# A change to a kernel

A Trainium2 kernel in raw Bass. Each change is traced through the code before it is run; then its result is given, and at the end why.

## The inputs

From the reference program:

~~~python
kernel_name = 'mk_decoder_postln_d1_seqx_r8_9a57c4'
~~~

The reference program's inputs, by name, type and shape:

~~~text
x: float32 [2, 256, 512]
ctx_4096: float32 [2, 512, 512]
L0_attn_ln_w: float32 [512]
L0_attn_ln_b: float32 [512]
L0_attn_Wq: float32 [512, 512]
L0_attn_Wk: float32 [128, 512]
L0_attn_Wv: float32 [128, 512]
L0_attn_Wo: float32 [512, 512]
L0_xattn_x1_scale: float32 [1]
L0_xattn_x1_zp: float32 [1]
L0_xattn_x2_scale: float32 [1]
L0_xattn_x2_zp: float32 [1]
L0_ffn_gate_qweight: int32 [64, 1376]
L0_ffn_gate_scales: float32 [4, 1376]
L0_ffn_gate_qzeros: int32 [4, 172]
L0_ffn_gate_g_idx: int32 [512]
L0_ffn_up_qweight: int32 [64, 1376]
L0_ffn_up_scales: float32 [4, 1376]
L0_ffn_up_qzeros: int32 [4, 172]
L0_ffn_up_g_idx: int32 [512]
L0_ffn_down_qweight: int32 [172, 512]
L0_ffn_down_scales: float32 [10, 512]
L0_ffn_down_qzeros: int32 [10, 64]
L0_ffn_down_g_idx: int32 [1376]
~~~

## The kernel

This version passes the check below. Parts that the changes do not touch are left out, as marked.

~~~python
from contextlib import ExitStack
import concourse.bass as bass
from concourse import mybir
F32, BF16, FP16, I32 = mybir.dt.float32, mybir.dt.bfloat16, mybir.dt.float16, mybir.dt.int32
ALU, ACT, AX = mybir.AluOpType, mybir.ActivationFunctionType, mybir.AxisListType
P = 128
B, S, D = 2, 256, 512
TILES = B * S // P
TPB = S // P
DC = D // P
HEADS, KV, DH = 32, 8, 16
REP = HEADS // KV
QB_BLOCKS, K_BLOCKS = HEADS // 2, KV // 2
QK = (HEADS + KV) * DH
CST_TRIG, CST_CODE, CST_SEL, CST_END = P, P + 2 * S, 4 * P + 2 * S, 4 * P + 2 * S + 2
WQ, WK, WV = 0, HEADS * DH, (HEADS + KV) * DH
WALL = (HEADS + 2 * KV) * DH
SET = 8
SETS = HEADS // SET
PAIRS = SET // 2
INTER = 1376
FC = -(-INTER // P)
GU, GD = D // P, INTER // P
MAGIC = 12582912.0
QB = 127.0
LN_EPS = 1e-5
ACT_MIN = 1e-5
PIECES = [(0, 512), (512, 512), (1024, INTER - 1024)]
def fwidth(j):
    return min(P, INTER - j * P)
def down_rows(j):
    if j < 8:
        return j, 8
    if j < 10:
        return 1024 + (j - 8), 2
    return 1280, 1
def gather_units():
    return [("gu", (m, c, p)) for p in range(len(PIECES)) for m in (1, 0) for c in range(DC)] + \
           [("down", j) for j in range(FC)]
def post_steps(b):
    return [(k, b) for k in ("attn_max", "attn_round", "attn_T", "attn_proj", "attn_ln", "ln_round", "ln_T",
                             "ctx_mm", "ctx_ln", "x2_T")]
SLOTS = B * SETS * PAIRS
MAX_LEAD = 8
SPLIT_END_AT = 4
CTX_REST_AT = 12
GU_SLOTS = 16
POST_FIRST, POST_END = 2, 8
DOWN_FIRST = 4
FFN_FIRST, FFN_EARLY = 8, 8
FILL = (1, 1, 0, 2, 1, 1, 1, 1, 1, 2)
DOWN_EARLY = 1
DOWN_CUTS = [(0, 4), (4, 8), (8, FC)]
def spread(steps, first, last):
    return [(first + n * (last - first) // len(steps), step) for n, step in enumerate(steps)]
def make_plan():
    ctx = [("ctx_op", (b, part, k)) for b in range(B) for part in range(2) for k in range(4)]
    plan = [("const", 0), ("wsum", 0), ("ln1_stats", 0), ("ln1", 0), ("trig", 0), ("xqT", 0), ("xqT", 1), ("indices", 0), ("wscale", 0),
            ("weights", 0), ("ln1_stats", 1), ("qkv", 0), ("v", 0), ("qkv", 1), ("v", 1), ("wosum", 0), ("ln1", 1),
            ("dup", 0), ("dup", 1), ("qkT", 0), ("qkT", 1), ("xqT", 2), ("xqT", 3), ("qkv", 2), ("v", 2), ("qkv", 3), ("v", 3),
            ("wo", 0)] + [("onehots", n) for n in range(3)] + ctx[:4] + [("dup", 2), ("dup", 3), ("qkT", 2), ("qkT", 3)] + ctx[4:8] + \
           [("scale_power", n) for n in range(3)] + [("split", 0), ("ints", 0)]
    ctx = ctx[8:]
    maxima = [("max", (s, q, pair)) for s in range(B * SETS) for q in range(TPB) for pair in range(PAIRS)]
    def max_steps(first, last):
        out = []
        for kind, (s, q, pair) in maxima[first:last]:
            out.append((kind, (s, q, pair)))
            if (q, pair) == (0, 0) and s >= 1:
                out.append(("maxT", s - 1))
            if pair == PAIRS - 1:
                out.append(("max_end", (s, q)))
        if first < len(maxima) <= last:
            out.append(("maxT", B * SETS - 1))
        return out
    extra = {z: [] for z in range(SLOTS + 1)}
    gather = gather_units()
    gu, down = gather[:6 * 4], gather[6 * 4:]
    half = SLOTS // B
    for z, step in spread(gu, 0, GU_SLOTS) + spread(post_steps(0), half + POST_FIRST, half + POST_END) + \
            spread(down, max(GU_SLOTS, half + DOWN_FIRST), SLOTS):
        extra[z].append(step)
    ffn = [("ffn", (0, j)) for j in range(FC)]
    for z, step in spread(ffn[:FFN_EARLY], half + FFN_FIRST, SLOTS):
        extra[z].append(step)
    ffn = ffn[FFN_EARLY:]
    lead = max_steps(0, 2 * MAX_LEAD)
    for n, step in enumerate(lead):
        plan += [step]
        if n == SPLIT_END_AT:
            plan += [("split_end", 0)]
        elif n == CTX_REST_AT:
            plan += ctx
    for z in range(SLOTS):
        ms = max_steps(2 * (z + MAX_LEAD), 2 * (z + MAX_LEAD) + 2)
        st, e, values = [("st", (z // 2, z % 2))], [x for x in extra[z] if x[0] != "ffn"], []
        if z % 2 == 0 and z >= 2:
            values += [("pv", z // 2 - 1)]
        if z % PAIRS == 1 and z > PAIRS:
            values += [("norm", z // PAIRS - 1)]
        inner = [x for x in extra[z] if x[0] == "ffn"]
        if inner:
            plan += inner + values + st + e[:1] + ms + e[1:]
        else:
            plan += ms[:1] + st + e[:1] + ms[1:] + values + e[1:]
        if z in (8, 9):
            plan += [("ctx_sum", z - 8)]
    plan += [("pv", SLOTS // 2 - 1), ("norm", B * SETS - 1)]
    post = post_steps(1)
    fill = ffn[:]
    for u in range(TPB):
        fill += [("down_mm", (0, u, c)) for c in range(3)] + [("down_out", (0, u))]
    for n, step in enumerate(post):
        plan += [step] + fill[:FILL[n]]
        fill = fill[FILL[n]:]
# ... lines 116 to 122 left out
    out, late = [], []
    for step in plan:
        if step[0] in ("gu", "down"):
            out += late + [("pre", step)]
            late = [step]
        elif step[0] in ("max", "norm", "attn_max", "attn_proj", "ctx_mm"):
            out += [step] + late
            late = []
        elif step[0] in ("st", "ffn", "down_mm"):
# ... lines 132 to 136 left out
def decoder_layer(nc, x, ctx, wT, woT, ln_w, ln_b, qscal, gidx, sc_all, zq_all, qg, qu, qd, cst, shifts, out):
    plan = make_plan()
    with ExitStack() as stack:
        def sb(name, shape, dt):
            return stack.enter_context(nc.sbuf_tensor(name, shape, dt))
        def sem(name):
            return stack.enter_context(nc.semaphore(name))
        state = sb("state", [P, TILES, D], F32)
        gb = sb("gb", [P, 2, D], F32)
        attn = gb
        tmp = sb("tmp", [P, TPB, 2, D], F32)
        region_a = sb("region_a", [P, FC * 2 * S], F32)
        w_raw = region_a[:, 0:DC * WALL].rearrange("p (c n) -> p c n", c=DC)
        wo_raw = region_a[:, DC * WALL:DC * (WALL + D)].rearrange("p (c n) -> p c n", c=DC)
        s_f32 = region_a[:, 0:INTER]
# ... lines 152 to 166 left out
        turn = down_rest[:, :, :].rearrange("p a n -> p (a n)")
        rot = [turn[:, n * QK:(n + 1) * QK] for n in range(2)]
        turned = [turn[:, (2 + n) * QK:(3 + n) * QK] for n in range(2)]
# ... lines 170 to 180 left out
        onehotT = w_up_flat[:, 3 * INTER - 19 * P // 2:3 * INTER].bitcast(BF16).rearrange("p (k r) -> p k r", k=19)
        ctx_raw = w_gu[:, 0, 0:3, :].rearrange("p c n -> p (c n)")[:, 0:B * DC * D].rearrange(
            "p (b c n) -> p b c n", b=B, c=DC)
        packed = [w_gu[:, m, DC - 1, :].bitcast(I32) for m in range(2)]
        packed_down = sb("packed_down", [P, 3, D], I32)
        nibbles = sb("nibbles", [P, 2, 512], I32)
        nib16 = sb("nib16", [P, 2, 512], BF16)
        s_rows = sb("s_rows", [P, INTER], BF16)
        z_rows = sb("z_rows", [P, INTER], BF16)
        trig = sb("trig", [P, TPB, 2 * DH], F32)
# ... lines 191 to 194 left out
        ident = sb("ident", [P, P], F32)
# ... lines 196 to 199 left out
        gixf = sb("gixf", [P, 3, 19], F32)
        shift = sb("shift", [P, DC + FC], I32)
        maxT = sb("maxT", [P, 4, S], FP16)
        small = sb("small", [P, 64], F32)
        stats = sb("stats", [P, TILES, 8], F32)
        mv = sb("mv", [P, TILES, 4], F32)
        rstd = sb("rstd", [P, TILES], F32)
        amax = sb("amax", [P, TPB, 4], F32)
        row_s = sb("row_s", [P, TILES, 4], F32)
# ... lines 209 to 214 left out
        rowcode = probs_flat[:, 2 * D:2 * D + 3 * P].rearrange("p (m r) -> p m r", m=3)
# ... lines 216 to 220 left out
        def w_halves(m, c, piece):
            n0, nn = PIECES[piece]
            both = w_gu[:, m, c, n0:n0 + nn].bitcast(FP16)
            return both[:, 0:nn], both[:, nn:2 * nn]
        def tmp16(u):
            return tmp[:, u, 0, 0:D // 2].bitcast(BF16)
        magic = small[:, 0:1]
        half_neg = small[:, 1:2]
        top, mid, unmagic = small[:, 2:3], small[:, 3:4], small[:, 36:37]
        row_sum = small[:, 37:41]
        inv_n = small[:, 4:8]
        wsum = small[:, 8:12]
        wmean = small[:, 12:16]
        wscale = small[:, 16:20]
# ... lines 235 to 244 left out
        st_bank = stack.enter_context(nc.psum_tensor("st_bank", [P, 4, 512], F32))
        dve_bank = [stack.enter_context(nc.psum_tensor(f"dve_bank{i}", [P, 512], F32)) for i in range(2)]
        pv_bank = stack.enter_context(nc.psum_tensor("pv_bank", [P, 512], F32))
        act_bank = stack.enter_context(nc.psum_tensor("act_bank", [P, 512], F32))
        in_x, in_w, in_wo = [sem(f"in_x{b}") for b in range(B)], sem("in_w"), sem("in_wo")
        in_gb, in_cst, in_s = sem("in_gb"), sem("in_cst"), sem("in_s")
        in_ctx, in_q, in_sc = [sem(f"in_ctx{b}") for b in range(B)], sem("in_q"), sem("in_sc")
        in_qd, in_trig = sem("in_qd"), sem("in_trig")
# ... lines 253 to 256 left out
        abank_full, abank_done = sem("abank_full"), sem("abank_done")
        wsum_ready, wscale_ready, w_scaled = sem("wsum_ready"), sem("wscale_ready"), sem("w_scaled")
        w_ready = sem("w_ready")
        const_ready = sem("const_ready")
        var_ready, rstd_ready = sem("var_ready"), sem("rstd_ready")
        norm_ready, scaled_ready = sem("norm_ready"), sem("scaled_ready")
        vscale_ready, fold_ready, gain_ready = sem("vscale_ready"), sem("fold_ready"), sem("gain_ready")
        rowq_ready = sem("rowq_ready")
# ... lines 265 to 267 left out
        wosum_ready, woscale_ready, wo_scaled, wo_ready = (sem(f"wo_{n}") for n in ("sum", "scale", "scaled", "ready"))
        ctx_step, ctx_ready = sem("ctx_step"), sem("ctx_ready")
# ... lines 270 to 275 left out
        onehotT_ready, srows_ready = sem("onehotT_ready"), sem("srows_ready")
# ... lines 277 to 286 left out
        units = gather_units()
        st_items, n = {}, 0
        for kind, i in plan:
# ... lines 290 to 293 left out
        for kind, i in plan:
# ... lines 295 to 301 left out
        def wait_taken(eng, item):
            eng.wait_ge(pair_free[item % 2], item // 2 + 1)
        def wait_exp(eng, n, part):
            wait_taken(eng, st_items["st", (n, part)])
        block = stack.enter_context(nc.Block())
        taken = {}
        n = 0
        for kind, i in plan:
# ... lines 310 to 313 left out
        def unit_size(unit):
            kind, i = unit
            return (P, PIECES[i[2]][1]) if kind == "gu" else (fwidth(i), D)
        class Ring:
            def __init__(self, slots):
                self.n, self.slots = 0, slots
            def fill(self, eng, free):
                if self.n >= self.slots:
                    eng.wait_ge(free, self.n - self.slots + 1)
                self.n += 1
                return (self.n - 1) % self.slots
            def take(self, eng, full):
                self.n += 1
                eng.wait_ge(full, self.n)
                return (self.n - 1) % self.slots
        class Pairs:
            def __init__(self):
                self.n = 0
            def fill(self, pe):
                if self.n >= 2:
                    pe.wait_ge(pair_free[self.n % 2], self.n // 2)
                self.n += 1
                return (self.n - 1) % 2
            def take(self, eng=None):
                self.n += 1
                if eng is not None:
                    eng.wait_ge(pair_full, self.n)
                return (self.n - 1) % 2
        @block.sync
        def _(sp):
            xt = x.rearrange("b (u p) d -> p (b u) d", p=P)
            sp.dma_start(state[:, 0:TPB, :], xt[:, 0:TPB, :]).then_inc(in_x[0], 16)
            sp.dma_start(gb[:, 0, :], ln_w.partition_broadcast(P)).then_inc(in_gb, 16)
            sp.dma_start(gb[:, 1, :], ln_b.partition_broadcast(P)).then_inc(in_gb, 16)
            sp.dma_start(ident[:, :], cst[:, 0:P]).then_inc(in_cst, 16)
            sp.dma_start(w_raw, wT).then_inc(in_w, 16)
            sp.dma_start(state[:, TPB:, :], xt[:, TPB:, :]).then_inc(in_x[1], 16)
            sp.dma_start(wo_raw, woT).then_inc(in_wo, 16)
            sp.dma_start(trig_rows, cst[0:DH, CST_TRIG:CST_CODE]).then_inc(in_trig, 16)
            sp.dma_start(scal[:, :], qscal).then_inc(in_s, 16)
            sp.dma_start(shift[:, :], shifts).then_inc(in_s, 16)
            sp.dma_start(gix[:, :], gidx).then_inc(in_s, 16)
            sp.dma_start(is_gu, cst[:, CST_SEL:CST_END]).then_inc(in_s, 16)
            sp.dma_start(zq[96:P, :], zq_all).then_inc(in_sc, 16)
            sp.dma_start(rowcode[:, :, :], cst[:, CST_CODE:CST_SEL]).then_inc(in_s, 16)
            for kind, i in plan:
                if kind == "weights":
                    for b in range(B):
                        sp.dma_start(ctx_raw[:, b, :, :], ctx[:, b, :, :]).then_inc(in_ctx[b], 16)
                if kind == "wo":
                    sp.wait_ge(wo_ready, 1)
                    sp.dma_start(s_f32[0:96, :], sc_all).then_inc(in_sc, 16)
                    sp.dma_start(packed[0], qg).then_inc(in_q, 16)
                    sp.dma_start(packed[1], qu).then_inc(in_q, 16)
                    sp.dma_start(packed_down[:, :, :], qd).then_inc(in_qd, 16)
                if kind == "down_out":
                    b, u = i
                    t = TPB * b + u
                    sp.wait_ge(out_ready, t + 1)
                    sp.dma_start(out.rearrange("b (u p) d -> p (b u) d", p=P)[:, t, :],
                                 state[:, t, :]).then_inc(stored, 16)
            sp.wait_ge(stored, 16 * TILES)
        @block.tensor
        def _(pe):
            ring, aring, pairs = Ring(2), Ring(1), Pairs()
            rows_done = [0]
            def transpose_rows(k, t=None):
                if t is None:
                    rows_done[0] += 1
                    pe.wait_ge(rowq_ready, rows_done[0])
                else:
                    pe.wait_ge(x1_cast, t + 1)
                aring.fill(pe, abank_done)
                dst = act_bank[:, 0:D // 2].bitcast(BF16)
                src = tmp16(k)
                for c in range(DC):
                    last = pe.transpose(dst[:, c * P:(c + 1) * P], src[:, c * P:(c + 1) * P], ident16[:, :])
                last.then_inc(abank_full, 1)
            for kind, i in plan:
                if kind == "wscale":
                    pe.wait_ge(wsum_ready, 3)
                    k = ring.fill(pe, bank_free)
                    pe.matmul(dve_bank[k][:, 0:3], ones[:, :], wsum[:, 0:3], start=True, stop=True).then_inc(bank_full, 1)
                if kind == "wo":
                    pe.wait_ge(wosum_ready, 1)
                    k = ring.fill(pe, bank_free)
                    pe.matmul(dve_bank[k][:, 0:1], ones[:, :], wsum[:, 3:4], start=True, stop=True).then_inc(bank_full, 1)
                if kind == "trig":
                    pe.wait_ge(in_cst, 16)
# ... lines 403 to 409 left out
                if kind == "xqT":
                    if i == 0:
                        pe.wait_ge(const_ready, 1)
                    transpose_rows(i % TPB)
                if kind == "qkv":
                    t = i
                    pe.wait_ge(w_ready, 1)
                    pe.wait_ge(abank_done, taken["xqT", t, t])
                    a = pairs.fill(pe)
                    for kc in range(DC):
# ... lines 420 to 534 left out
                if kind == "pv":
# ... lines 536 to 538 left out
                    if n == 0:
                        pe.wait_ge(abank_done, taken["v", TILES - 1, TILES - 1])
# ... lines 541 to 560 left out
                if kind == "attn_T":
                    for u in range(TPB):
                        transpose_rows(u)
                if kind == "attn_proj":
                    for u in range(TPB):
                        t = TPB * i + u
                        pe.wait_ge(wo_ready, 1)
                        pe.wait_ge(abank_done, taken["attn_T", i, u])
                        k = ring.fill(pe, bank_free)
                        for kc in range(DC):
# ... lines 571 to 573 left out
                if kind == "ln_T":
                    for u in range(TPB):
                        transpose_rows(u, TPB * i + u)
                if kind == "ctx_mm":
                    for u in range(TPB):
                        t = TPB * i + u
                        pe.wait_ge(abank_done, taken["ln_T", i, u])
                        k = ring.fill(pe, bank_free)
                        for kc in range(DC):
# ... lines 583 to 635 left out
        def _(act):
            aring, pairs = Ring(1), Pairs()
            rows_scaled = [0]
            def scale_rows(src):
                for u in range(TPB):
                    rows_scaled[0] += 1
                    act.wait_ge(norm_ready, rows_scaled[0])
                    act.activation(tmp[:, u, 1, :], src(u), ACT.Copy, scale=amax[:, u, 2:3]).then_inc(scaled_ready, 1)
            def evacuate_rows(t):
                aring.take(act, abank_full)
                act.activation(rowT[:, :, t * P:(t + 1) * P],
                               act_bank[:, 0:D // 2].bitcast(BF16).rearrange("p (c t) -> p c t", c=DC),
                               ACT.Copy).then_inc(abank_done, 1)
            def cast(n):
                kk, nn = unit_size(units[n])
                act.wait_ge(unpacked, n + 1)
                if n >= 2:
                    wait_taken(act, st_items[units[n - 2]])
                act.activation(nib16[0:kk, n % 2, 0:nn], nibbles[0:kk, n % 2, 0:nn], ACT.Copy).then_inc(nib_ready, 1)
            for kind, i in plan:
# ... lines 656 to 691 left out
                if kind == "v":
# ... lines 693 to 695 left out
                    act.activation(v_rows[:, i, :, 0:DH], act_bank[:, 0:P].rearrange("p (g d) -> p g d", g=KV),
                                   ACT.Copy, scale=row_s[:, i, 1:2]).then_inc(abank_done, 1)
                if kind == "ctx_op":
                    b, part, k = i
                    raw, quantised = (m[:, b, 2 * part:2 * part + 2, :] for m in (ctx_raw, ctx_q))
                    if k == 0:
                        act.wait_ge(in_ctx[b], 16)
                        act.wait_ge(const_ready, 2)
                    else:
                        act.wait_ge(ctx_step, 3 * (2 * b + part) + k)
                    if k == 0:
                        act.activation(raw, raw, ACT.Relu, scale=inv_s[:, 1:2], bias=scal[:, 3:4]).then_inc(ctx_step, 1)
                    if k == 1:
                        act.activation(raw, raw, ACT.Identity, bias=magic).then_inc(ctx_step, 1)
                    if k == 2:
                        act.activation(raw, raw, ACT.Relu, scale=-1.0, bias=top).then_inc(ctx_step, 1)
                    if k == 3:
                        act.activation(quantised, raw, ACT.Identity, scale=-1.0, bias=mid).then_inc(ctx_ready, 1)
                if kind == "onehots":
                    n0, n1 = 8 * i, min(19, 8 * i + 8)
                    aring.take(act, abank_full)
                    act.activation(onehot[:, n0:n1, :],
                                   act_bank[:, :].bitcast(BF16).rearrange("p (k r) -> p k r", r=P)[:, 0:n1 - n0, :],
                                   ACT.Copy).then_inc(abank_done, 1)
                if kind == "split":
                    act.wait_ge(in_sc, 32)
# ... lines 722 to 799 left out
        def _(pool):
            n = 0
            steps = [0]
            def done(ins):
                steps[0] += 1
                ins.then_inc(pool_step, 1)
                pool.wait_ge(pool_step, steps[0])
# ... lines 807 to 811 left out
            pool.wait_ge(const_ready, 1)
            for kind, i in plan:
# ... lines 814 to 829 left out
                if kind == "indices":
# ... lines 831 to 839 left out
                    for m, (c0, c1) in enumerate(((0, DC), (DC, 2 * DC), (2 * DC, 19))):
                        done(pool.tensor_tensor(onehotT[:, c0:c1, :], rowcode[:, m, :].unsqueeze(1).to_broadcast([P, c1 - c0, P]),
                                                f[:, 0, c0:c1].unsqueeze(2).to_broadcast([P, c1 - c0, P]), ALU.subtract))
                    done(pool.tensor_scalar(onehotT, onehotT, 0.0, None, ALU.is_equal))
                    pool.sem_inc(onehotT_ready, 1)
                    done(pool.memset(s_rows[96:P, :].bitcast(F32), 0.0))
                    done(pool.memset(z_rows[0:96, :].bitcast(F32), 0.0))
                if kind == "split":
                    pool.wait_ge(s_split, 2)
                    pool.tensor_tensor(s_rest[0:96, :], s_f32[0:96, :], s_part[0:96, :], ALU.subtract).then_inc(s_rest_ready, 1)
                    pool.wait_ge(s_rest_ready, 1)
                if kind == "ints":
# ... lines 852 to 864 left out
        def _(dve):
            ring = Ring(2)
            steps, lns, scaled = [0], [0], [0]
            def link(*instructions):
                for ins in instructions:
                    steps[0] += 1
                    ins.then_inc(dve_step, 1)
                dve.wait_ge(dve_step, steps[0])
            def statistics(tiles):
                link(*[dve.bn_stats(stats[:, t, 0:6], state[:, t, :]) for t in tiles])
                link(*[dve.bn_aggr(mv[:, t, 0:2], stats[:, t, 0:6]) for t in tiles])
                for t in tiles:
                    dve.tensor_scalar(mv[:, t, 2:3], mv[:, t, 1:2], LN_EPS, None, ALU.add).then_inc(var_ready, 1)
                lns[0] += len(tiles)
            def normalise(tiles):
                dve.wait_ge(rstd_ready, lns[0])
                link(*[dve.tensor_scalar(state[:, t, :], state[:, t, :], mv[:, t, 0:1], rstd[:, t:t + 1],
                                         ALU.subtract, ALU.mult) for t in tiles])
# ... lines 883 to 896 left out
            def row_scales(tiles):
                dve.wait_ge(abank_done, taken["trig", 0, 0])
                link(*[dve.tensor_tensor(row_s[:, t, 1:2], row_s[:, t, 0:1], wmean[:, 2:3], ALU.mult) for t in tiles],
                     *[dve.tensor_scalar(trig_s[:, t, :], trig[:, t % TPB, :], row_s[:, t, 0:1], qk_gain, ALU.mult, ALU.mult)
                       for t in tiles])
                dve.sem_inc(vscale_ready, 1)
            def quantise_rows(tiles, src):
                link(*[dve.tensor_reduce(amax[:, u, 0:1], src(u), AX.X, ALU.max, apply_absolute_value=True) for u in range(TPB)])
                link(*[dve.tensor_scalar(row_s[:, t, 0:1], amax[:, u, 0:1], ACT_MIN, 1.0 / QB, ALU.max, ALU.mult)
                       for u, t in enumerate(tiles)])
            for kind, i in plan:
                if kind == "const":
# ... lines 909 to 913 left out
                    dve.wait_ge(in_cst, 16)
# ... lines 915 to 919 left out
                    dve.sem_inc(const_ready, 1)
                if kind == "wscale":
                    k = ring.take(dve, bank_full)
                    link(dve.tensor_tensor(wmean[:, 0:3], dve_bank[k][:, 0:3], inv_n[:, 0:3], ALU.mult))
                    dve.tensor_scalar(wmean[:, 0:3], wmean[:, 0:3], 1e-5, None, ALU.max).then_inc(bank_free, 1)
                    dve.wait_ge(bank_free, ring.n)
                    dve.reciprocal(wscale[:, 0:3], wmean[:, 0:3]).then_inc(wscale_ready, 1)
                    dve.scalar_tensor_tensor(out=qk_fold, in0=wmean[:, 0:1], scalar=float(DH) ** -0.5, in1=wmean[:, 1:2],
                                             op0=ALU.mult, op1=ALU.mult).then_inc(fold_ready, 1)
                    dve.wait_ge(in_s, 80)
# ... lines 930 to 934 left out
                    dve.scalar_tensor_tensor(out=ss_off12, in0=ss_off1, scalar=float(D), in1=off2,
                                             op0=ALU.mult, op1=ALU.mult).then_inc(const_ready, 1)
                    dve.wait_ge(gain_ready, 1)
                    row_scales(range(TPB))
                if kind == "weights":
                    for n, (a, e) in enumerate(((WQ, WK), (WK, WV), (WV, WALL))):
                        dve.wait_ge(w_scaled, n + 1)
                        link(dve.tensor_scalar(w_q[:, :, a:e], w_raw[:, :, a:e], MAGIC, MAGIC, ALU.add, ALU.subtract))
                        last = dve.tensor_scalar(w_q[:, :, a:e], w_q[:, :, a:e], 1.0, -1.0, ALU.min, ALU.max)
                    last.then_inc(w_ready, 1)
                    dve.tensor_tensor(sel[:, :, :], ones[:, :].unsqueeze(1).to_broadcast([P, REP, P]),
                                      is_max.unsqueeze(2).to_broadcast([P, REP, P]), ALU.mult).then_inc(sel_ready, 1)
                if kind == "wo":
                    k = ring.take(dve, bank_full)
                    link(dve.tensor_tensor(wmean[:, 3:4], dve_bank[k][:, 0:1], inv_n[:, 3:4], ALU.mult))
                    dve.tensor_scalar(wmean[:, 3:4], wmean[:, 3:4], 1e-5, None, ALU.max).then_inc(bank_free, 1)
                    dve.wait_ge(bank_free, ring.n)
                    dve.reciprocal(wscale[:, 3:4], wmean[:, 3:4]).then_inc(woscale_ready, 1)
# ... lines 953 to 958 left out
                if kind == "ln1":
# ... lines 960 to 962 left out
                    if b >= 1:
                        dve.wait_ge(abank_done, taken["xqT", TPB * b - 1, TPB * b - 1])
                    link(*[dve.scalar_tensor_tensor(out=tmp[:, u, 1, :], in0=state[:, t, :], scalar=mv[:, t, 0:1],
                                                    in1=gb[:, 0, :], op0=ALU.subtract, op1=ALU.mult)
                           for u, t in enumerate(tiles)])
                    dve.wait_ge(rstd_ready, lns[0])
                    link(*[dve.scalar_tensor_tensor(out=tmp[:, u, 0, :], in0=tmp[:, u, 1, :], scalar=rstd[:, t:t + 1],
                                                    in1=gb[:, 1, :], op0=ALU.mult, op1=ALU.add) for u, t in enumerate(tiles)])
                    quantise_rows(tiles, lambda u: tmp[:, u, 0, :])
                    for u, t in enumerate(tiles):
                        link(dve.reciprocal(amax[:, u, 2:3], row_s[:, t, 0:1]))
                    link(*[dve.tensor_scalar(tmp[:, u, 1, :], tmp[:, u, 0, :], amax[:, u, 2:3], None, ALU.mult) for u in range(TPB)])
                    for u in range(TPB):
                        dve.tensor_scalar(tmp16(u), tmp[:, u, 1, :], MAGIC, MAGIC, ALU.add, ALU.subtract).then_inc(rowq_ready, 1)
# ... lines 977 to 1184 left out
def kernel(**inputs):
# ... lines 1186 to 1189 left out
    def pack(m):
        return np.ascontiguousarray(m.reshape(-1, P, m.shape[1]).transpose(1, 0, 2))
    part = np.arange(P)
# ... lines 1193 to 1226 left out
    qd = a["L0_ffn_down_qweight"]
    qd = np.ascontiguousarray(qd.reshape(INTER // 8, D // 8, 8).transpose(0, 2, 1)).reshape(INTER // 8, D)
# ... lines 1229 to 1247 left out
    args = [nc.dram_tensor(n, v.shape, mybir.dt.from_np(v.dtype), kind="ExternalInput").ap() for n, v in arrays.items()]
    out = nc.dram_tensor("out", (B, S, D), F32, kind="ExternalOutput").ap()
# ... lines 1250 to 1253 left out
~~~

## The check

Each version is built for the chip and then run in the instruction-level simulator with its race detector on. The run must end, and the outputs must be finite and agree with the reference within bounds. A version can fail by a data race, a semaphore race, a deadlock, NaN or inf, wrong values, a read of memory that it has not written, or a refusal by the build. The simulator fills memory that was never written with NaN and refuses most reads of bytes that still belong to an earlier tile. The race detector takes semaphore waits and drains, with what follows from them, as order. Queue order serves between TensorE's matmuls and transposes, except in the row-tile case below; on another engine it does not order a compute instruction's write after an earlier compute instruction's read, whatever the distance. It also counts as data races, when nothing orders them, two engines on one PSUM bank and 32-partition quadrant, reads included; two matmuls from different row tiles of one tiling mode into one bank and quadrant; and two Pool instructions in which different Q7 cores both read or both write the same 16 partitions, the cores being counted from each operand's start partition. A wait on an engine's compute instruction covers its earlier compute instructions. Most reads of SBUF or PSUM bytes last written under another tensor's name are refused, padding included.

## Change 1, to the kernel above

~~~diff
--- before.py
+++ after.py
@@ -40,77 +40,75 @@
 def post_steps(b):
     return [(k, b) for k in ("attn_max", "attn_round", "attn_T", "attn_proj", "attn_ln", "ln_round", "ln_T",
                              "ctx_mm", "ctx_ln", "x2_T")]
-SLOTS = B * SETS * PAIRS
+SLOTS = SETS * PAIRS
 MAX_LEAD = 8
-SPLIT_END_AT = 4
-CTX_REST_AT = 12
-GU_SLOTS = 16
-POST_FIRST, POST_END = 2, 8
-DOWN_FIRST = 4
-FFN_FIRST, FFN_EARLY = 8, 8
-FILL = (1, 1, 0, 2, 1, 1, 1, 1, 1, 2)
+GU_EARLY = 14
+FILL = (1, 1, 1, 1, 1, 1, 1, 1, 1, 2)
 DOWN_EARLY = 1
 DOWN_CUTS = [(0, 4), (4, 8), (8, FC)]
 def spread(steps, first, last):
     return [(first + n * (last - first) // len(steps), step) for n, step in enumerate(steps)]
-def make_plan():
-    ctx = [("ctx_op", (b, part, k)) for b in range(B) for part in range(2) for k in range(4)]
-    plan = [("const", 0), ("wsum", 0), ("ln1_stats", 0), ("ln1", 0), ("trig", 0), ("xqT", 0), ("xqT", 1), ("indices", 0), ("wscale", 0),
-            ("weights", 0), ("ln1_stats", 1), ("qkv", 0), ("v", 0), ("qkv", 1), ("v", 1), ("wosum", 0), ("ln1", 1),
-            ("dup", 0), ("dup", 1), ("qkT", 0), ("qkT", 1), ("xqT", 2), ("xqT", 3), ("qkv", 2), ("v", 2), ("qkv", 3), ("v", 3),
-            ("wo", 0)] + [("onehots", n) for n in range(3)] + ctx[:4] + [("dup", 2), ("dup", 3), ("qkT", 2), ("qkT", 3)] + ctx[4:8] + \
-           [("scale_power", n) for n in range(3)] + [("split", 0), ("ints", 0)]
-    ctx = ctx[8:]
-    maxima = [("max", (s, q, pair)) for s in range(B * SETS) for q in range(TPB) for pair in range(PAIRS)]
+def attention(b, lead_extra, slot_extra):
+    maxima = [("max", (s, q, pair)) for s in range(SETS * b, SETS * (b + 1)) for q in range(TPB) for pair in range(PAIRS)]
     def max_steps(first, last):
         out = []
         for kind, (s, q, pair) in maxima[first:last]:
             out.append((kind, (s, q, pair)))
-            if (q, pair) == (0, 0) and s >= 1:
+            if (q, pair) == (0, 0) and s > SETS * b:
                 out.append(("maxT", s - 1))
             if pair == PAIRS - 1:
                 out.append(("max_end", (s, q)))
         if first < len(maxima) <= last:
-            out.append(("maxT", B * SETS - 1))
+            out.append(("maxT", SETS * (b + 1) - 1))
         return out
-    extra = {z: [] for z in range(SLOTS + 1)}
-    gather = gather_units()
-    gu, down = gather[:6 * 4], gather[6 * 4:]
-    half = SLOTS // B
-    for z, step in spread(gu, 0, GU_SLOTS) + spread(post_steps(0), half + POST_FIRST, half + POST_END) + \
-            spread(down, max(GU_SLOTS, half + DOWN_FIRST), SLOTS):
-        extra[z].append(step)
-    ffn = [("ffn", (0, j)) for j in range(FC)]
-    for z, step in spread(ffn[:FFN_EARLY], half + FFN_FIRST, SLOTS):
-        extra[z].append(step)
-    ffn = ffn[FFN_EARLY:]
-    lead = max_steps(0, 2 * MAX_LEAD)
-    for n, step in enumerate(lead):
-        plan += [step]
-        if n == SPLIT_END_AT:
-            plan += [("split_end", 0)]
-        elif n == CTX_REST_AT:
-            plan += ctx
+    plan = []
+    for n in range(2 * MAX_LEAD):
+        plan += max_steps(n, n + 1) + lead_extra.get(n, [])
+    n0 = b * SLOTS // 2
     for z in range(SLOTS):
         ms = max_steps(2 * (z + MAX_LEAD), 2 * (z + MAX_LEAD) + 2)
-        st, e, values = [("st", (z // 2, z % 2))], [x for x in extra[z] if x[0] != "ffn"], []
+        st, e = [("st", (n0 + z // 2, z % 2))], slot_extra.get(z, [])
+        values = []
         if z % 2 == 0 and z >= 2:
-            values += [("pv", z // 2 - 1)]
+            values += [("pv", n0 + z // 2 - 1)]
         if z % PAIRS == 1 and z > PAIRS:
-            values += [("norm", z // PAIRS - 1)]
-        inner = [x for x in extra[z] if x[0] == "ffn"]
-        if inner:
-            plan += inner + values + st + e[:1] + ms + e[1:]
-        else:
-            plan += ms[:1] + st + e[:1] + ms[1:] + values + e[1:]
-        if z in (8, 9):
-            plan += [("ctx_sum", z - 8)]
-    plan += [("pv", SLOTS // 2 - 1), ("norm", B * SETS - 1)]
-    post = post_steps(1)
-    fill = ffn[:]
+            values += [("norm", SETS * b + z // PAIRS - 1)]
+        plan += ms[:1] + st + e[:1] + ms[1:] + values + e[1:]
+    return plan + [("pv", n0 + SLOTS // 2 - 1), ("norm", SETS * (b + 1) - 1)]
+def gather_slots(steps, first, last):
+    out = {}
+    for z, step in spread(steps, first, last):
+        out.setdefault(z, []).append(step)
+    return out
+def make_plan():
+    relu, clip, cast = ([("ctx_op", (b, part, k)) for b in range(B) for part in range(2)] for k in range(3))
+    units = gather_units()
+    gu, down = units[:2 * DC * len(PIECES)], units[2 * DC * len(PIECES):]
+    plan = [("const", 0), ("wsum", 0), ("ln1_stats", 0), ("ident", 0), ("ln1", 0), ("wscale", 0), ("ln1_round", 0), ("trig", 0),
+            ("xqT", 0), ("xqT", 1), ("weights", 0), ("ln1_stats", 1), ("indices", 0), ("wosum", 0), ("onehotT", 0), ("ctx_consts", 0),
+            ("qkv", 0), ("v", 0), ("qkv", 1), ("v", 1)] + relu[:2] + [("dup", 0), ("dup", 1), ("qkT", 0), ("qkT", 1)]
+    lead = {0: clip[:2], 1: [("onehots", n) for n in range(3)], 2: cast[:2], 3: [("wo", 0)], 4: relu[2:],
+            5: [("scale_power", 0)], 6: [("scale_power", 1)], 7: [("scale_power", 2), ("split", 0)], 8: [("ints", 0)],
+            9: clip[2:], 12: [("split_end", 0)], 15: cast[2:]}
+    early = gather_slots(gu[:GU_EARLY], 0, SLOTS)
+    early[4].append(("ctx_sum", 0))
+    early[6].append(("ctx_sum", 1))
+    plan += attention(0, lead, early)
+    late = [gu[n:n + 1] for n in range(GU_EARLY, len(gu))]
+    second = {"attn_max": late[0], "attn_round": [("ln1", 1)], "attn_T": late[1], "attn_proj": late[2], "attn_ln": [],
+              "ln_round": [("ln1_round", 1), ("xqT", 2), ("xqT", 3)], "ln_T": late[3] + late[4],
+              "ctx_mm": [("qkv", 2), ("v", 2), ("qkv", 3), ("v", 3)], "ctx_ln": [("dup", 2), ("dup", 3)],
+              "x2_T": [("qkT", 2), ("qkT", 3)]}
+    for step in post_steps(0):
+        plan += [step] + second[step[0]]
+    ffn = [("ffn", (0, j)) for j in range(FC)]
+    lead = gather_slots(ffn[:4] + late[5] + late[6] + late[7], 0, 2 * MAX_LEAD)
+    slots = gather_slots(late[8] + late[9] + down[:1] + ffn[4:6] + down[1:4] + ffn[6:8] + down[4:7] + ffn[8:9] + down[7:], 0, SLOTS)
+    plan += attention(1, lead, slots)
+    fill = ffn[9:]
     for u in range(TPB):
         fill += [("down_mm", (0, u, c)) for c in range(3)] + [("down_out", (0, u))]
-    for n, step in enumerate(post):
+    for n, step in enumerate(post_steps(1)):
         plan += [step] + fill[:FILL[n]]
         fill = fill[FILL[n]:]
     plan += fill
@@ -143,8 +141,8 @@
             return stack.enter_context(nc.semaphore(name))
         state = sb("state", [P, TILES, D], F32)
         gb = sb("gb", [P, 2, D], F32)
-        attn = gb
         tmp = sb("tmp", [P, TPB, 2, D], F32)
+        attn = tmp[:, :, 1, :]
         region_a = sb("region_a", [P, FC * 2 * S], F32)
         w_raw = region_a[:, 0:DC * WALL].rearrange("p (c n) -> p c n", c=DC)
         wo_raw = region_a[:, DC * WALL:DC * (WALL + D)].rearrange("p (c n) -> p c n", c=DC)
@@ -166,6 +164,7 @@
         w_down += [down_rest[:, j, :] for j in range(FC - DOWN_EARLY)]
         turn = down_rest[:, :, :].rearrange("p a n -> p (a n)")
         rot = [turn[:, n * QK:(n + 1) * QK] for n in range(2)]
+        ln1_tmp = [tmp, turn[:, 0:2 * TPB * D].rearrange("p (u a d) -> p u a d", u=TPB, a=2)]
         turned = [turn[:, (2 + n) * QK:(3 + n) * QK] for n in range(2)]
         halves = [turn[:, (4 + 2 * n) * QK:(6 + 2 * n) * QK].bitcast(FP16).rearrange("p (k a d) -> p k a d", a=4, d=DH)
                   for n in range(2)]
@@ -205,6 +204,7 @@
         mv = sb("mv", [P, TILES, 4], F32)
         rstd = sb("rstd", [P, TILES], F32)
         amax = sb("amax", [P, TPB, 4], F32)
+        amax1 = sb("amax1", [P, TPB, 4], F32)
         row_s = sb("row_s", [P, TILES, 4], F32)
         mrow = sb("mrow", [P, TPB, SET], F32)
         mhalf = sb("mhalf", [P, TPB, P], FP16)
@@ -224,6 +224,8 @@
             return both[:, 0:nn], both[:, nn:2 * nn]
         def tmp16(u):
             return tmp[:, u, 0, 0:D // 2].bitcast(BF16)
+        def ln1_16(b, u):
+            return ln1_tmp[b][:, u, 0, 0:D // 2].bitcast(BF16)
         magic = small[:, 0:1]
         half_neg = small[:, 1:2]
         top, mid, unmagic = small[:, 2:3], small[:, 3:4], small[:, 36:37]
@@ -266,14 +268,15 @@
         q_stacked, qk_stacked = sem("q_stacked"), sem("qk_stacked")
         v_cleared, m_cleared, sel_ready = sem("v_cleared"), sem("m_cleared"), sem("sel_ready")
         wosum_ready, woscale_ready, wo_scaled, wo_ready = (sem(f"wo_{n}") for n in ("sum", "scale", "scaled", "ready"))
-        ctx_step, ctx_ready = sem("ctx_step"), sem("ctx_ready")
+        ctx_step, ctx_clipped, ctx_ready = sem("ctx_step"), sem("ctx_clipped"), sem("ctx_ready")
+        ident_ready, ctx_const_ready = sem("ident_ready"), sem("ctx_const_ready")
         m_ready = sem("m_ready")
         probs_used = sem("probs_used")
         oT_ready, attn_ready = sem("oT_ready"), sem("attn_ready")
         high_w, low_w = sem("high_w"), sem("low_w")
         smax_ready, power_ready, x2_halved, x2_split = sem("smax_ready"), sem("power_ready"), sem("x2_halved"), sem("x2_split")
         s_powered = sem("s_powered")
-        onehotT_ready, srows_ready = sem("onehotT_ready"), sem("srows_ready")
+        index_ready, onehotT_ready, srows_ready = sem("index_ready"), sem("onehotT_ready"), sem("srows_ready")
         x1_ready, x1_scaled, x1_rounded, x1_cast = sem("x1_ready"), sem("x1_scaled"), sem("x1_rounded"), sem("x1_cast")
         x2_ready = sem("x2_ready")
         tanh_ready, h_ready = sem("tanh_ready"), sem("h_ready")
@@ -356,16 +359,14 @@
             sp.dma_start(is_gu, cst[:, CST_SEL:CST_END]).then_inc(in_s, 16)
             sp.dma_start(zq[96:P, :], zq_all).then_inc(in_sc, 16)
             sp.dma_start(rowcode[:, :, :], cst[:, CST_CODE:CST_SEL]).then_inc(in_s, 16)
+            for b in range(B):
+                sp.dma_start(ctx_raw[:, b, :, :], ctx[:, b, :, :]).then_inc(in_ctx[b], 16)
+            sp.dma_start(packed[0], qg).then_inc(in_q, 16)
+            sp.dma_start(packed[1], qu).then_inc(in_q, 16)
+            sp.dma_start(packed_down[:, :, :], qd).then_inc(in_qd, 16)
+            sp.wait_ge(w_ready, 1)
+            sp.dma_start(s_f32[0:96, :], sc_all).then_inc(in_sc, 16)
             for kind, i in plan:
-                if kind == "weights":
-                    for b in range(B):
-                        sp.dma_start(ctx_raw[:, b, :, :], ctx[:, b, :, :]).then_inc(in_ctx[b], 16)
-                if kind == "wo":
-                    sp.wait_ge(wo_ready, 1)
-                    sp.dma_start(s_f32[0:96, :], sc_all).then_inc(in_sc, 16)
-                    sp.dma_start(packed[0], qg).then_inc(in_q, 16)
-                    sp.dma_start(packed[1], qu).then_inc(in_q, 16)
-                    sp.dma_start(packed_down[:, :, :], qd).then_inc(in_qd, 16)
                 if kind == "down_out":
                     b, u = i
                     t = TPB * b + u
@@ -377,7 +378,7 @@
         def _(pe):
             ring, aring, pairs = Ring(2), Ring(1), Pairs()
             rows_done = [0]
-            def transpose_rows(k, t=None):
+            def transpose_rows(src, t=None):
                 if t is None:
                     rows_done[0] += 1
                     pe.wait_ge(rowq_ready, rows_done[0])
@@ -385,12 +386,12 @@
                     pe.wait_ge(x1_cast, t + 1)
                 aring.fill(pe, abank_done)
                 dst = act_bank[:, 0:D // 2].bitcast(BF16)
-                src = tmp16(k)
                 for c in range(DC):
                     last = pe.transpose(dst[:, c * P:(c + 1) * P], src[:, c * P:(c + 1) * P], ident16[:, :])
                 last.then_inc(abank_full, 1)
             for kind, i in plan:
                 if kind == "wscale":
+                    pe.wait_ge(const_ready, 1)
                     pe.wait_ge(wsum_ready, 3)
                     k = ring.fill(pe, bank_free)
                     pe.matmul(dve_bank[k][:, 0:3], ones[:, :], wsum[:, 0:3], start=True, stop=True).then_inc(bank_full, 1)
@@ -409,8 +410,8 @@
                     last.then_inc(abank_full, 1)
                 if kind == "xqT":
                     if i == 0:
-                        pe.wait_ge(const_ready, 1)
-                    transpose_rows(i % TPB)
+                        pe.wait_ge(ident_ready, 1)
+                    transpose_rows(ln1_16(i // TPB, i % TPB))
                 if kind == "qkv":
                     t = i
                     pe.wait_ge(w_ready, 1)
@@ -560,7 +561,7 @@
                     last.then_inc(bank_full, 1)
                 if kind == "attn_T":
                     for u in range(TPB):
-                        transpose_rows(u)
+                        transpose_rows(tmp16(u))
                 if kind == "attn_proj":
                     for u in range(TPB):
                         t = TPB * i + u
@@ -573,7 +574,7 @@
                         last.then_inc(bank_full, 1)
                 if kind == "ln_T":
                     for u in range(TPB):
-                        transpose_rows(u, TPB * i + u)
+                        transpose_rows(tmp16(u), TPB * i + u)
                 if kind == "ctx_mm":
                     for u in range(TPB):
                         t = TPB * i + u
@@ -700,17 +701,11 @@
                     raw, quantised = (m[:, b, 2 * part:2 * part + 2, :] for m in (ctx_raw, ctx_q))
                     if k == 0:
                         act.wait_ge(in_ctx[b], 16)
-                        act.wait_ge(const_ready, 2)
-                    else:
-                        act.wait_ge(ctx_step, 3 * (2 * b + part) + k)
-                    if k == 0:
+                        act.wait_ge(ctx_const_ready, 1)
                         act.activation(raw, raw, ACT.Relu, scale=inv_s[:, 1:2], bias=scal[:, 3:4]).then_inc(ctx_step, 1)
-                    if k == 1:
-                        act.activation(raw, raw, ACT.Identity, bias=magic).then_inc(ctx_step, 1)
                     if k == 2:
-                        act.activation(raw, raw, ACT.Relu, scale=-1.0, bias=top).then_inc(ctx_step, 1)
-                    if k == 3:
-                        act.activation(quantised, raw, ACT.Identity, scale=-1.0, bias=mid).then_inc(ctx_ready, 1)
+                        act.wait_ge(ctx_clipped, 2 * b + part + 1)
+                        act.activation(quantised, raw, ACT.Identity, bias=unmagic).then_inc(ctx_ready, 1)
                 if kind == "onehots":
                     n0, n1 = 8 * i, min(19, 8 * i + 8)
                     aring.take(act, abank_full)
@@ -809,6 +804,8 @@
             pool.wait_ge(v_cleared, 1)
             pool.memset(mhalf[:, :, :].rearrange("p q x -> p (q x)").bitcast(F32), 0.0).then_inc(m_cleared, 1)
             pool.wait_ge(m_cleared, 1)
+            done(pool.memset(s_rows[96:P, :].bitcast(F32), 0.0))
+            done(pool.memset(z_rows[0:96, :].bitcast(F32), 0.0))
             pool.wait_ge(const_ready, 1)
             for kind, i in plan:
                 if kind in ("ln1_stats", "attn_proj", "ctx_mm", "down_out"):
@@ -837,13 +834,7 @@
                     done(pool.tensor_tensor(f[:, 2, :], f[:, 0, :], f[:, 1, :], ALU.add))
                     for cols, g in ((gu_cols, GU), (d_cols, GD)):
                         done(pool.tensor_scalar(f[:, 0, cols], f[:, 2, cols], 0.0, float(g - 1), ALU.max, ALU.min))
-                    for m, (c0, c1) in enumerate(((0, DC), (DC, 2 * DC), (2 * DC, 19))):
-                        done(pool.tensor_tensor(onehotT[:, c0:c1, :], rowcode[:, m, :].unsqueeze(1).to_broadcast([P, c1 - c0, P]),
-                                                f[:, 0, c0:c1].unsqueeze(2).to_broadcast([P, c1 - c0, P]), ALU.subtract))
-                    done(pool.tensor_scalar(onehotT, onehotT, 0.0, None, ALU.is_equal))
-                    pool.sem_inc(onehotT_ready, 1)
-                    done(pool.memset(s_rows[96:P, :].bitcast(F32), 0.0))
-                    done(pool.memset(z_rows[0:96, :].bitcast(F32), 0.0))
+                    pool.sem_inc(index_ready, 1)
                 if kind == "split":
                     pool.wait_ge(s_split, 2)
                     pool.tensor_tensor(s_rest[0:96, :], s_f32[0:96, :], s_part[0:96, :], ALU.subtract).then_inc(s_rest_ready, 1)
@@ -900,7 +891,7 @@
                      *[dve.tensor_scalar(trig_s[:, t, :], trig[:, t % TPB, :], row_s[:, t, 0:1], qk_gain, ALU.mult, ALU.mult)
                        for t in tiles])
                 dve.sem_inc(vscale_ready, 1)
-            def quantise_rows(tiles, src):
+            def quantise_rows(tiles, src, amax=amax):
                 link(*[dve.tensor_reduce(amax[:, u, 0:1], src(u), AX.X, ALU.max, apply_absolute_value=True) for u in range(TPB)])
                 link(*[dve.tensor_scalar(row_s[:, t, 0:1], amax[:, u, 0:1], ACT_MIN, 1.0 / QB, ALU.max, ALU.mult)
                        for u, t in enumerate(tiles)])
@@ -911,13 +902,15 @@
                          dve.memset(ones[:, :], 1.0), dve.memset(ones16[:, :], 1.0),
                          dve.memset(inv_n[:, 0:1], 1.0 / (HEADS * DH * D)), dve.memset(inv_n[:, 1:3], 1.0 / (KV * DH * D)),
                          dve.memset(inv_n[:, 3:4], 1.0 / (D * D)))
+                    dve.sem_inc(const_ready, 1)
+                if kind == "ident":
                     dve.wait_ge(in_cst, 16)
                     link(dve.tensor_copy(ident16[:, :], ident[:, :]), dve.tensor_copy(identh[:, :], ident[:, :]),
                          dve.tensor_tensor(sel_sum, ident[:, 0:2 * REP], ident[:, P // 2:P // 2 + 2 * REP], ALU.add))
                     parts = sel_sum.rearrange("p (r a) -> p r a", a=2)
                     link(dve.scalar_tensor_tensor(out=is_max, in0=parts[:, :, 0], scalar=-1.0, in1=parts[:, :, 1],
                                                   op0=ALU.mult, op1=ALU.subtract))
-                    dve.sem_inc(const_ready, 1)
+                    dve.sem_inc(ident_ready, 1)
                 if kind == "wscale":
                     k = ring.take(dve, bank_full)
                     link(dve.tensor_tensor(wmean[:, 0:3], dve_bank[k][:, 0:3], inv_n[:, 0:3], ALU.mult))
@@ -926,6 +919,7 @@
                     dve.reciprocal(wscale[:, 0:3], wmean[:, 0:3]).then_inc(wscale_ready, 1)
                     dve.scalar_tensor_tensor(out=qk_fold, in0=wmean[:, 0:1], scalar=float(DH) ** -0.5, in1=wmean[:, 1:2],
                                              op0=ALU.mult, op1=ALU.mult).then_inc(fold_ready, 1)
+                if kind == "ctx_consts":
                     dve.wait_ge(in_s, 80)
                     link(dve.reciprocal(inv_s[:, 0:1], scal[:, 0:1]), dve.reciprocal(inv_s[:, 1:2], scal[:, 2:3]),
                          dve.tensor_scalar(off1, scal[:, 1:2], -1.0, 128.0, ALU.mult, ALU.add),
@@ -933,15 +927,28 @@
                          dve.tensor_tensor(ss, scal[:, 0:1], scal[:, 2:3], ALU.mult))
                     link(dve.tensor_tensor(ss_off1, ss, off1, ALU.mult), dve.tensor_tensor(ss_off2, ss, off2, ALU.mult))
                     dve.scalar_tensor_tensor(out=ss_off12, in0=ss_off1, scalar=float(D), in1=off2,
-                                             op0=ALU.mult, op1=ALU.mult).then_inc(const_ready, 1)
-                    dve.wait_ge(gain_ready, 1)
-                    row_scales(range(TPB))
+                                             op0=ALU.mult, op1=ALU.mult).then_inc(ctx_const_ready, 1)
+                if kind == "ctx_op" and i[2] == 1:
+                    b, part, k = i
+                    raw = ctx_raw[:, b, 2 * part:2 * part + 2, :]
+                    dve.wait_ge(ctx_step, 2 * b + part + 1)
+                    dve.tensor_scalar(raw, raw, 255.0, MAGIC, ALU.min, ALU.add).then_inc(ctx_clipped, 1)
+                if kind == "onehotT":
+                    dve.wait_ge(index_ready, 1)
+                    parts = []
+                    for m, (c0, c1) in enumerate(((0, DC), (DC, 2 * DC), (2 * DC, 19))):
+                        parts.append(dve.tensor_tensor(onehotT[:, c0:c1, :], rowcode[:, m, :].unsqueeze(1).to_broadcast([P, c1 - c0, P]),
+                                                       gixf[:, 0, c0:c1].unsqueeze(2).to_broadcast([P, c1 - c0, P]), ALU.is_equal))
+                    link(*parts)
+                    dve.sem_inc(onehotT_ready, 1)
                 if kind == "weights":
                     for n, (a, e) in enumerate(((WQ, WK), (WK, WV), (WV, WALL))):
                         dve.wait_ge(w_scaled, n + 1)
                         link(dve.tensor_scalar(w_q[:, :, a:e], w_raw[:, :, a:e], MAGIC, MAGIC, ALU.add, ALU.subtract))
                         last = dve.tensor_scalar(w_q[:, :, a:e], w_q[:, :, a:e], 1.0, -1.0, ALU.min, ALU.max)
                     last.then_inc(w_ready, 1)
+                    dve.wait_ge(gain_ready, 1)
+                    row_scales(range(TPB))
                     dve.tensor_tensor(sel[:, :, :], ones[:, :].unsqueeze(1).to_broadcast([P, REP, P]),
                                       is_max.unsqueeze(2).to_broadcast([P, REP, P]), ALU.mult).then_inc(sel_ready, 1)
                 if kind == "wo":
@@ -960,20 +967,23 @@
                     b = i
                     tiles = range(TPB * b, TPB * b + TPB)
                     dve.wait_ge(in_gb, 32)
-                    if b >= 1:
-                        dve.wait_ge(abank_done, taken["xqT", TPB * b - 1, TPB * b - 1])
-                    link(*[dve.scalar_tensor_tensor(out=tmp[:, u, 1, :], in0=state[:, t, :], scalar=mv[:, t, 0:1],
+                    y = ln1_tmp[b]
+                    link(*[dve.scalar_tensor_tensor(out=y[:, u, 1, :], in0=state[:, t, :], scalar=mv[:, t, 0:1],
                                                     in1=gb[:, 0, :], op0=ALU.subtract, op1=ALU.mult)
                            for u, t in enumerate(tiles)])
-                    dve.wait_ge(rstd_ready, lns[0])
-                    link(*[dve.scalar_tensor_tensor(out=tmp[:, u, 0, :], in0=tmp[:, u, 1, :], scalar=rstd[:, t:t + 1],
+                    dve.wait_ge(rstd_ready, TPB * (b + 1))
+                    link(*[dve.scalar_tensor_tensor(out=y[:, u, 0, :], in0=y[:, u, 1, :], scalar=rstd[:, t:t + 1],
                                                     in1=gb[:, 1, :], op0=ALU.mult, op1=ALU.add) for u, t in enumerate(tiles)])
-                    quantise_rows(tiles, lambda u: tmp[:, u, 0, :])
+                    quantise_rows(tiles, lambda u: y[:, u, 0, :], amax1)
                     for u, t in enumerate(tiles):
-                        link(dve.reciprocal(amax[:, u, 2:3], row_s[:, t, 0:1]))
-                    link(*[dve.tensor_scalar(tmp[:, u, 1, :], tmp[:, u, 0, :], amax[:, u, 2:3], None, ALU.mult) for u in range(TPB)])
-                    for u in range(TPB):
-                        dve.tensor_scalar(tmp16(u), tmp[:, u, 1, :], MAGIC, MAGIC, ALU.add, ALU.subtract).then_inc(rowq_ready, 1)
+                        link(dve.reciprocal(amax1[:, u, 2:3], row_s[:, t, 0:1]))
+                if kind == "ln1_round":
+                    b = i
+                    tiles = range(TPB * b, TPB * b + TPB)
+                    y = ln1_tmp[b]
+                    link(*[dve.tensor_scalar(y[:, u, 1, :], y[:, u, 0, :], amax1[:, u, 2:3], None, ALU.mult) for u in range(TPB)])
+                    for u in range(TPB):
+                        dve.tensor_scalar(ln1_16(b, u), y[:, u, 1, :], MAGIC, MAGIC, ALU.add, ALU.subtract).then_inc(rowq_ready, 1)
                     if b >= 1:
                         row_scales(tiles)
                 if kind == "qkv":
~~~

### Trace

1. Hunks, in order.
- Plan: `SLOTS` 64 becomes 32 per batch (SETS 4, PAIRS 4 give 16·2 over both batches before and 16 now). `attention(b, ...)` is run per batch. `ln1`, `xqT`, `qkv`, `v`, `dup` and `qkT` of tiles 2 and 3 move behind `attention(0)`.
- `attn` moves from `gb` to `tmp[:, :, 1, :]`. `ln1_tmp[1]` is `turn[:, 0:2048]`. `amax1` and `ln1_16` are new.
- New semaphores: `ctx_clipped`, `ident_ready`, `ctx_const_ready`, `index_ready`.
- SP: ctx, packed and qd loads are issued early, and `s_f32` waits on `w_ready`.
- PE: `transpose_rows(src)`, `const_ready` at `wscale`, `ident_ready` at `xqT`.
- ACT: `ctx_op` has two ACT stages, with a DVE clip between.
- Pool: memsets move up, and `onehotT` moves to DVE.
- DVE: split steps `ident`, `ctx_consts`, `onehotT`, `ln1_round`; `row_scales` moves into `weights`.

2. The first line's SLOTS counts are corrected. HEADS 32, SET 8, so SETS = 4 and PAIRS = 4. The old SLOTS is 2·4·4 = 32, the new one 16 per batch. In `attention(0)` n0 = 0 and z runs 0..15; `st` takes n 0..7, and `pv` appears at z = 2 (pv 0), 4 (pv 1), up to z = 14 (pv 6), with pv 7 at the end. In `attention(1)` n0 = 1·16//2 = 8, giving pv 8..15. Maxima per batch: 4·2·4 = 32; the lead takes 16 and the slots 2 each, 32 in all. Closed.

3. Units. `gu` has 24, 14 early, and `late` has 10 one-element lists, 0..9, all used once. `down` has 11: 1+3+3+4. `ffn` has 11: 4+2+2+1, plus 2 in `fill`. Piece 0 is units 0..7, piece 1 is 8..15, piece 2 is 16..23. ffn 0..3 needs piece 0 (early), ffn 4..7 piece 1 (done with `late[1]`), and ffn 8 follows `late[9]`. Nothing is read before its gather.

4. ctx chain. `ctx_step` is incremented by the Relu alone, in order (0,0),(0,1),(1,0),(1,1), values 1..4. DVE waits `2 * b + part + 1`, and ACT waits the same count on `ctx_clipped`. Relu is in `relu[:2]` before the lead, clip at lead 0, cast at lead 2; the second half runs at 4, 9 and 15. No cycle. Value: the clip gives MAGIC + q, and the cast adds `unmagic`. Does that give q − 128, as `off2` wants? The value of `unmagic` is in left-out lines (909 to 910); its setting cannot be checked here. The x1 path, with the names `x1_scaled`, `x1_rounded`, `x1_cast`, suggests the same form. Left open.

5. Constants. `ident16` is now written under `ident_ready`, and PE waits on it at `xqT` 0, after which every later transpose follows. `ones` and `inv_n` come under `const_ready`, and PE now waits for that at `wscale`. `const_ready` reaches only 1; the printed wait for 2 has become `ctx_const_ready`. `in_s` has five DMAs, 80, so `dve.wait_ge(in_s, 80)` holds.

6. `onehotT` on DVE reads `rowcode` and `gixf`. Its wait is `index_ready`, raised by Pool after `done(...)`; Pool's own wait on `in_s` is in left-out lines. Both inputs start at partition 0, so the same quadrant, which the Trainium skill's VectorE page asks for. PE's onehots at lead 1 come later in the plan than DVE's step.

7. `ln1_tmp[1]` in `turn`: columns 0:2048 lie on `rot` (0:1280) and part of `turned` (1280:2560). `ln1_16(1, u)` is at 0:256 and 1024:1280. PE's `xqT` 2 and 3 read them, and both precede `qkv` 2 on PE. A consumer of the qkv pair that waits for its matmul is therefore after both transposes. `rowq_ready`: ln1_round(0) makes 2, attn_round(0) 4, ln1_round(1) 6, which is PE's counting order. `dve.wait_ge(rstd_ready, TPB * (b + 1))` asks 4 for b = 1, reached by `ln1_stats` 1 early. `amax1` keeps ACT's reads of `amax` apart.

8. SP. `s_f32` covers `region_a[:, 0:1376]`, inside `w_raw` (0:3072). `w_ready` comes after the linked reads of `w_raw`. `wo_raw` starts at 3072, so it is not touched. `packed` is `w_gu[:, m, 3, :]`, and `ctx_raw` takes 4096 of the 4128 columns of c 0..2, so they are disjoint.

9. Waits by tile name that the reorder touches. `taken` maps a step to the `abank_done` count at which its act_bank use is evacuated, numbered in plan order. `taken["xqT", t, t]` in `qkv` is behind xqT t in both plans. `taken["trig", 0, 0]` in `row_scales` is behind `trig`. PE's `pv` has:
`if n == 0:` / `pe.wait_ge(abank_done, taken["v", TILES - 1, TILES - 1])`.
TILES − 1 = 3. No hunk touches this line. In the old plan `("v", 3)` came before every `pv`. Does it still?

10. New order on PE: v 0, v 1, qkT 0/1, the lead with the onehots in it, then slots z = 0, 1, 2. At z = 2, `("pv", 0)` is issued. `("v", 3)` stands in `second["ctx_mm"]`, after the whole of `attention(0)` and after attn_proj(0). Between lie at least attn_T (2 fills), xqT 2 and 3, ln_T (2 fills), v 2 and v 3, all fills of act_bank by PE. Each `abank_done` increment of ACT follows an `aring.take` on `abank_full`, which PE raises for that fill.

11. Can the count arrive otherwise? `abank_done` is one per evacuation, and `taken["v", 3, 3]` includes v 3's own. PE's stream is blocked at pv 0, so it never issues the fill for v 3; ACT waits on `abank_full`, and the value stays at least eight short. The definition of `n` in `pv` (lines 536 to 538) is left out. With `n0 + z // 2 - 1` as the step's index, the first `pv` carries 0, and `n == 0` as a first-use guard is the natural reading. The count does not depend on timing, so every schedule stops there.

12. Other places, briefly. `attn` in `tmp[:, :, 1, :]` makes `scale_rows` work in place, element by element at the same address, which is harmless. Whether norm of batch 1 meets readers of `tmp` from post_steps(0) rests partly on left-out lines and comes after the stop.

13. Weighing. The certain fault is PE's wait at pv 0 for v of tile 3, which the same engine issues only later; it is met in slot 2 of the first batch. The `unmagic` value and the `tmp` reuse are open, and both would show only after it. The forecast is that PE waits for ever, with ACT and the rest behind it.

Verdict before the run: it deadlocks (chance of passing: 5 in 100).

### Result

The version deadlocked.

~~~text
DeadlockException: Deadlock detected!
simulate(): machine quiescent with 9 timeline(s) still parked — deadlock:
  Core 0: ACT waits for PE, PE waits for ACT.
  Core 0: ACT is stuck at I-1963 (Activation, kernel.py:749): pair_full (Sem115) is 10 and must be >= 11. PE I-348 (Matmult, kernel.py:533) would add 1, but comes 12 instructions after I-334, where PE is stuck; 64 more instructions would add to it.
  Core 0: PE is stuck at I-334 (EventSemaphore, just before kernel.py:549): abank_done (Sem121) is 10 and must be >= 20. ACT I-1984 (Activation, kernel.py:743) would add 1, but comes 13 instructions after I-1963, where ACT is stuck; 21 more instructions would add to it.
  Core 0: PL is stuck at I-2506 (TensorTensor, kernel.py:821): high_w (Sem155) is 2 and must be >= 3. ACT I-1971 (Activation, kernel.py:738) would add 1, but comes 5 instructions after I-1963, where ACT is stuck; 21 more instructions would add to it.
  Core 0: DVE is stuck at I-2891 (TensorReduce, kernel.py:1076): bank_full (Sem118) is 28 and must be >= 29. PE I-341 (Matmult, kernel.py:483) would add 1, but comes 6 instructions after I-334, where PE is stuck; 85 more instructions would add to it.
  Core 0: SP is stuck at I-74 (DMACopy, kernel.py:374): out_ready (Sem183) is 0 and must be >= 1. DVE I-3506 (EventSemaphore, just before kernel.py:1150) would add 1, but comes 38
~~~

## Trying a fix

Steps 9 to 11 found it: PE's stuck I-334 is the `pv` guard, whose `abank_done` stands at 10 of 20; ACT at `pair_full` 10 of 11 only waits for PE. A repair can ask each batch's first `pv` for that batch's own last `v`.

~~~diff
--- before.py
+++ after.py
@@ -538,6 +538,7 @@
                     s, kc = n // TPB, n % TPB
                     b, g0 = s // SETS, (SET * (s % SETS)) // REP
-                    if n == 0:
-                        pe.wait_ge(abank_done, taken["v", TILES - 1, TILES - 1])
+                    if i % (SLOTS // 2) == 0:
+                        last_v = TPB * (i // (SLOTS // 2)) + TPB - 1
+                        pe.wait_ge(abank_done, taken["v", last_v, last_v])
                     if kc == 0 and s >= 1:
                         pe.wait_ge(oT_ready, s)
~~~

`SLOTS // 2` is 8, so `pv` 0 waits for `v` 1 and `pv` 8 for `v` 3; both evacuations precede their `pv` in the plan, and `v_rows` stays guarded in both batches. The remaining risk is what the stop hid: the value of `unmagic`, the reuse of `tmp` by `attn`, and `turn` under `ln1_tmp[1]`, each resting partly on left-out lines. A pass is somewhat more likely than not. Chance of passing: 62 in 100.

The patched version passed the check.

The pass confirms that the change of the guard lets the run end without a race and with values within bounds. It does not prove `unmagic`, `attn` in `tmp` or `ln1_tmp[1]` one by one, since no run tested those hunks alone, and the patched version was not run on a chip. The patch cures the fault: each batch keeps its guard on `v_rows`, and the new step order stays whole. The lines that would show `pv` 0 to 7 reading `v_rows` of tiles 0 and 1 only are left out; the pass with values within bounds bears it out.

## Why change 1 failed

The deciding rule comes from the code and the message: an engine cannot pass a wait whose count needs increments that depend on its own later instructions. Before the change, `("v", 3)` preceded every `pv` in the plan, which protected the same line. A chip would hang too (not run); the Trainium skill's page on debugging hangs lists an unsatisfiable set of semaphore waits as a cause.

The trace in hindsight. The forecast was right. Steps 9 to 11 decided it, by setting the untouched wait against the moved `("v", 3)`. The shortfall of "at least eight" agrees with the message's ten. Step 11's "ACT waits on `abank_full`" is not where ACT stops: the message parks it on `pair_full`, which leaves the verdict unchanged.

Step 1 is false in "`SLOTS` 64 becomes 32 per batch": B·SETS·PAIRS is 2·4·4 = 32, and it becomes 16. Step 2 corrects this. Step 2's "the slots 2 each" holds only for the first eight slots of a batch; its total of 32 is right.

Steps 9 and 11 rested on left-out definitions of `taken` and of `n` in `pv`; the message bears out the stop that they predicted. Step 4's doubt about `unmagic` and step 12's about `tmp` concern lines that the repair does not touch. The patched version keeps them and passes, so neither fails this check.

To carry over. When the steps of a plan are reordered, check every unedited wait whose count includes the increment of a moved step (here the wait that names `TILES - 1`) for increments that now depend on later instructions of the waiting engine.
